# A change to a kernel

A Trainium2 kernel in raw Bass. Each change is traced through the code before it is run; then its result is given, and at the end why.

## The inputs

From the reference program:

~~~python
kernel_name = 'mk_seq_preln_d2_jaxref_r4_bf4af1'
~~~

The reference program's inputs, by name, type and shape:

~~~text
L0_attn_x: float32 [8, 512, 256]
L0_attn_W_in: float32 [256, 1024]
L0_attn_conv_k: float32 [4, 256, 512]
L0_attn_conv_b: float32 [512]
L0_attn_W_x: float32 [512, 96]
L0_attn_W_dt: float32 [64, 512]
L0_attn_b_dt: float32 [512]
L0_attn_A_log: float32 [512, 16]
L0_attn_D: float32 [512]
L0_attn_W_out: float32 [512, 256]
L0_ffn_ln1_w: float32 [256]
L0_ffn_ln1_b: float32 [256]
L0_ffn_ln2_w: float32 [256]
L0_ffn_ln2_b: float32 [256]
L0_ffn_conv_w: float32 [256, 1, 3]
L0_ffn_attn_w: float32 [256, 768]
L0_ffn_proj_w: float32 [256, 256]
L0_ffn_router_w: float32 [256, 4]
L0_ffn_expert_wv: float32 [4, 256, 2048]
L0_ffn_expert_proj: float32 [4, 1024, 256]
L1_attn_W_in: float32 [256, 1024]
L1_attn_conv_w: float32 [512, 1, 4]
L1_attn_ln_gamma: float32 [512]
L1_attn_ln_beta: float32 [512]
L1_attn_W_xproj: float32 [512, 33]
L1_attn_A_param: float32 [512, 16]
L1_attn_D: float32 [512]
L1_attn_W_out: float32 [512, 256]
L1_ffn_Wg: float32 [16, 256]
L1_ffn_bias_corr: float32 [16]
L1_ffn_W1: float32 [16, 128, 256]
L1_ffn_W2: float32 [16, 256, 128]
L1_ffn_Ws1: float32 [256, 256]
L1_ffn_Ws2: float32 [256, 256]
~~~

## The kernel

This version passes the check below. Parts that the changes do not touch are left out, as marked.

~~~python
from contextlib import ExitStack
import numpy as np
import concourse.bass as bass
from concourse import mybir
from concourse.alu_op_type import AluOpType as ALU
F32 = mybir.dt.float32
BF16 = mybir.dt.bfloat16
I32 = mybir.dt.int32
ACT = mybir.ActivationFunctionType
AX = mybir.AxisListType
NB = 8
T = 512
# ... lines 13 to 21 left out
    def take(self, shape, dt=F32, parts=128):
        n = int(np.prod(shape))
        w = n if dt == F32 else (n + 1) // 2
        a = self.t[0:parts, self.at:self.at + w]
        self.at += w
        assert self.at <= self.end, (self.at, self.end)
        if dt != F32:
            a = a.bitcast(dt)
        if len(shape) == 2:
            a = a.rearrange("p (a b) -> p a b", b=shape[1])
        elif len(shape) == 3:
            a = a.rearrange("p (a b c) -> p a b c", b=shape[1], c=shape[2])
        return a
# ... lines 35 to 42 left out
class Turns:
    def __init__(self, bufs, sems, before=None):
        self.bufs, self.sems, self.n = bufs, sems, len(bufs)
        self.before = before or [0] * len(bufs)
    def buf(self, use):
        return self.bufs[use % self.n]
    def over(self, use):
        return self.sems[use % self.n], 1
    def done(self, use):
        return self.sems[use % self.n], use // self.n + 1 + self.before[use % self.n]
class Landings:
    def __init__(self, sems, before):
        self.sems, self.n, self.before = sems, len(sems), before
    def over(self, use):
        return self.sems[use % self.n], 16
    def done(self, use):
        return self.sems[use % self.n], 16 * (use // self.n + 1) + self.before[use % self.n]
# ... lines 60 to 118 left out
    def ring(self, bufs, uses, at=0):
        n = len(bufs)
        before = self.free_n[at:at + n]
# ... lines 122 to 125 left out
        before = self.land_n[at:at + n]
# ... lines 127 to 156 left out
class StageA:
    def __init__(self, m):
        self.m = m
        ar = Arena(m.Z, m.LO, m.HI)
# ... lines 161 to 169 left out
        self.rest = ar.take([3, 512])
# ... lines 171 to 186 left out
        self.turned = m.banks[4:6]
# ... lines 188 to 197 left out
        self.uses = first
# ... lines 199 to 214 left out
    def bank(self, *step):
        ring = self.rings[self.RINGS[step[0]]]
        r = self.uses[self.RINGS[step[0]]][step]
        if step[0] in ("conv", "step") and step[1] == 0:
            c = step[2]
            return self.turned[c % 2], ring.over(r), ring.done(r - 2) if c > 1 else None
        if step[:2] == ("lift", 0):
            c = step[2]
            return self.m.banks[7 - c % 2], ring.over(r), ring.done(r - 2) if c > 1 else ring.done(self.uses[1]["flip", 0, 1])
        return ring.buf(r), ring.over(r), ring.done(r - 1) if r else None
    def made(self, *step):
        n = self.RINGS[step[0]]
        return self.s[f"made{n}"], self.uses[n][step] + 1
    def over(self, *step):
        n = self.RINGS[step[0]]
        return self.rings[n].done(self.uses[n][step])
# ... lines 231 to 294 left out
    def walk(self, **do):
        for what, *at in self.steps:
            if what in do:
                do[what](*at)
    def sp(self, e):
# ... lines 300 to 326 left out
        def recall(b):
            e.wait_ge(*self.summed(16 * b + 14))
            if b + 2 < NB:
                e.wait_ge(*self.made("flip", b + 2, 1))
            e.wait_ge(*self.made("step", b + 1, 3))
            e.wait_ge(*self.made("side", b + 1))
            e.wait_ge(s["d_scr"], 16 * (b + 2))
            e.dma_start(self.rest, self.sum(16 * b + 14)).then_inc(s["d_recall"], 16)
        self.walk(spill=spill, fill=fill, recall=recall)
    def pe(self, e):
# ... lines 337 to 347 left out
        def tap(w):
            e.wait_ge(s["win_t"], 3)
            e.wait_ge(s["d_conv"], 64)
            if w == 3:
                e.wait_ge(*self.over("flip", 0, 1))
# ... lines 353 to 359 left out
        def bank(*step):
            o, over, before = self.bank(*step)
            if before:
                e.wait_ge(*before)
            return o
        def flip(b, kb):
# ... lines 366 to 376 left out
        def conv(b, c, i):
            w, k = divmod(i, 2)
            if i == 0:
# ... lines 380 to 383 left out
                for kb in range(2):
                    e.wait_ge(*self.over("flip", b, kb))
# ... lines 386 to 431 left out
        def back(b, c):
# ... lines 433 to 440 left out
        def proj(b, j, q):
            i, k = divmod(q, 4)
            t = 2 * j + i
            if q == 0:
                bank("proj", b, j)
                for c in range(4):
                    e.wait_ge(*self.over("back", b, c))
# ... lines 448 to 467 left out
        self.walk(win=win, tap=tap, flip=flip, lift=lift, conv=conv, mix=mix, mixc=mixc, side=side, step=step, turn=turn, back=back, proj=proj,
                  last_back=last_back, last_proj=last_proj)
    def act(self, e):
# ... lines 471 to 485 left out
        def evac(out, *step, func=ACT.Copy, **kw):
            o, over, before = self.bank(*step)
            e.wait_ge(*self.made(*step))
            e.activation(out, o[0:out.shape[0], :], func, **kw).then_inc(*over)
        def rstd(b):
            e.wait_ge(s["moments"], b + 1)
            act_rstd(e, m, own, self.sb).then_inc(s["rstd"], 1)
        def norm(b):
            s6, mv, r = self.sb
            e.wait_ge(s["nb"], b + 1)
            if b:
                e.wait_ge(*self.made("flip", b - 1, 1))
            if b >= 3:
                e.wait_ge(*self.made("back", b - 3, 3))
# ... lines 500 to 503 left out
        def flipped(b, kb):
            if b:
                e.wait_ge(*self.made("conv", b - 1, 3))
                e.wait_ge(*self.made("lift", b - 1, 3))
            evac(self.n_fm[:, kb, 3:515], "flip", b, kb)
        def lifted(b, c):
            if b >= 2:
                e.wait_ge(*self.made("proj", b - 2, 1))
# ... lines 512 to 530 left out
        def mixed(b):
            if b:
                e.wait_ge(s["d_scr"], 16 * b)
                e.wait_ge(*self.made("step", b - 1, 3))
                e.wait_ge(*self.made("side", b - 1))
            if b >= 2:
                e.wait_ge(*self.made("back", b - 2, 3))
# ... lines 538 to 570 left out
        self.walk(won=won, tapped=tapped, rstd=rstd, norm=norm, flipped=flipped, lifted=lifted, conved=conved, silu=silu, siluc=siluc, mixed=mixed, softh=softh,
                  stepped=stepped, soft=soft, drive=drive, turn=turn)
    def dve(self, e):
# ... lines 574 to 589 left out
        def stats(b):
# ... lines 591 to 595 left out
            dve_stats(e, own, lambda i: m.X[:, 4 * b + i, :], self.sb).then_inc(s["moments"], 1)
        def minus(b):
            s6, mv, r = self.sb
            e.wait_ge(s["rstd"], b + 1)
            e.scalar_tensor_tensor(self.nb, mv[:, :, 0], -1.0, r, ALU.mult, ALU.mult).then_inc(s["nb"], 1)
        def sided(b):
            o, over, before = self.bank("side", b)
            e.wait_ge(*self.made("side", b))
# ... lines 604 to 648 left out
        def first_turn(k):
# ... lines 650 to 652 left out
            if n == 0:
                e.wait_ge(*self.over("side", b))
                if b >= 2:
                    e.wait_ge(*self.made("back", b - 2, 3))
# ... lines 657 to 660 left out
        def gate(b, c):
            y, over, before = self.bank("back", b, c)
            z = self.zs[b % 2][:, c, :]
            e.wait_ge(*self.made("back", b, c))
# ... lines 665 to 669 left out
        def back_to_x(b, j):
            o, over, before = self.bank("proj", b, j)
            e.wait_ge(*self.made("proj", b, j))
# ... lines 673 to 686 left out
        self.walk(won=won, tapped=tapped, stats=stats, minus=minus, sided=sided, clip=clip, cliph=cliph, duh=duh, recur=recur, turn=turn, gate=gate,
                  back_to_x=back_to_x, join=join, last_gate=last_gate, last_x=last_x)
    def pool(self, e):
# ... lines 690 to 720 left out
        def odd(b):
            e.wait_ge(*self.summed(16 * b + 15))
            e.wait_ge(s["d_recall"], 16 * (b + 1))
            e.dma_start(self.rest, self.sum(16 * b + 15), accum_op=ALU.add).then_inc(s["d_rest_odd"], 16)
        self.walk(du=du, fill=fill, add=add, odd=odd)
class Route:
# ... lines 727 to 729 left out
    def __init__(self, m, ar, stage):
# ... lines 731 to 744 left out
        self.s = {n: m.lasting("r_" + n) for n in (
            "d_r", "d_fill", "moments", "rstd", "nb", "nt", "prod", "ob", "posi", "d_rows")}
# ... lines 747 to 752 left out
    def pe_steps(self, e):
        m, s, ring, uses, prod = self.m, self.s, self.b.ring, self.b.uses, self.s["prod"]
        def bank(*step):
            r = uses[step]
            e.wait_ge(*ring.done(r - 2))
            return ring.buf(r)
        def route(b, p):
            if p == 4:
                e.wait_ge(s["nt"], b + 1)
                for kb in range(2):
                    o = bank("route", b, 4, kb)
                    for i in range(4):
                        ins = e.transpose(o[:, i * 128:(i + 1) * 128], self.nt[b][i][:, kb * 128:(kb + 1) * 128], m.ident)
                    ins.then_inc(prod, 1)
            elif p == 6:
                for kb in range(2):
                    e.wait_ge(*ring.done(uses["route", b, 4, kb]))
                e.wait_ge(s["d_r"], 48)
                o = bank("route", b, 6)
# ... lines 772 to 775 left out
                ins.then_inc(prod, 1)
            elif p == 8:
                o = bank("route", b, 8)
# ... lines 779 to 785 left out
                ins.then_inc(prod, 1)
        return route
    def act_steps(self, e):
        m, s, ring, uses, vec = self.m, self.s, self.b.ring, self.b.uses, self.m.vec
        def route(b, p):
            s6, mv, r = self.sb
            if p == 1:
                e.wait_ge(s["moments"], b + 1)
                act_rstd(e, m, m.own["act"], self.sb).then_inc(s["rstd"], 1)
            elif p == 3:
                e.wait_ge(s["nb"], b + 1)
                if b < NB - 1:
                    e.wait_ge(self.b.s["hc"], min(b + 4, NB) + 1)
# ... lines 799 to 804 left out
            elif p == 5:
                if b < NB - 1:
                    e.wait_ge(self.b.s["pj"], 2 * (b + 1))
                for kb in range(2):
                    u = uses["route", b, 4, kb]
                    e.wait_ge(*self.b.made["route", b, 4, kb])
                    e.activation(self.h2[b][:, kb, :], ring.buf(u), ACT.Identity, bias=vec["ln2b"][:, kb:kb + 1],
# ... lines 812 to 820 left out
    def dve_steps(self, e):
        m, s, own, ring, uses = self.m, self.s, self.m.own["dve"], self.b.ring, self.b.uses
        lg, gt, eq, a, ebase = self.lg, self.gt, self.eq, self.rt, self.tab[:, 67:75]
        def route(b, p):
            o, shape = self.oh[:, 4 * b:4 * b + 4, :], [128, 4, 4, 4]
            row, col = lg.unsqueeze(2).to_broadcast(shape), lg.unsqueeze(3).to_broadcast(shape)
            if p == 0:
# ... lines 828 to 831 left out
                dve_stats(e, own, lambda i: m.R2[:, 4 * b + i, :], self.sb).then_inc(s["moments"], 1)
            elif p == 2:
                s6, mv, r = self.sb
                e.wait_ge(s["rstd"], b + 1)
                e.scalar_tensor_tensor(self.nb, mv[:, :, 0], -1.0, r, ALU.mult, ALU.mult).then_inc(s["nb"], 1)
            elif p == 7:
                u = uses["route", b, 6]
                e.wait_ge(*self.b.made["route", b, 6])
                e.tensor_copy(lg.rearrange(FLAT), ring.buf(u)[:, 0:16]).then_inc(*ring.over(u))
                e.wait_ge(*ring.done(u))
# ... lines 842 to 854 left out
            elif p == 9:
                u = uses["route", b, 8]
                bk = ring.buf(u)
                e.wait_ge(*self.b.made["route", b, 8])
# ... lines 859 to 865 left out
                self.run_set = ring.done(u)
# ... lines 867 to 886 left out
            e.indirect_dma_start(self.rows_n, bass.IndirectOffsetOnAxis(ap=self.posi[:, c:c + 1], axis=0),
                                 self.nt[b][p - 10], None).then_inc(s["d_rows"], 16)
        return route
class StageB:
    LAG = 3
    QUADS = 4 * NB
# ... lines 893 to 904 stand in the diff
    def __init__(self, m):
# ... lines 906 to 912 stand in the diff
        self.sel = ar.take([8, 128], BF16, parts=96)
        self.sb, self.sb2 = take_stats(ar), take_stats(ar)
        self.hp, self.hc = ar.take([2, 514]), ar.take([2, 512])
        self.hn = self.hc.rearrange("p a (b c) -> p (a b) c", c=256)
        self.kr = [ar.take([512]) for _ in range(2)]
        self.parts = [ar.take([3, 512], BF16) for _ in range(2)]
        self.stacks = [[ar.take([8, 512], BF16) for _ in range(3)] for _ in range(2)]
        self.vt = [ar.take([4, 16, 32]) for _ in range(2)]
        self.t1 = ar.take([2, 512])
        self.pt = [ar.take([512]) for _ in range(8)]
        self.nm = [ar.take([4, 8]) for _ in range(2)]
        self.rest = ar.take([512])
# ... lines 925 to 927 left out
        self.ys, self.yf = ar.take([4, 128]), ar.take([2, 512])
        self.ubank, self.tbank = m.banks[0:2], m.banks[2:4]
        self.pvb, self.end = m.banks[4], m.banks[5]
        self.route = Route(m, ar, self)
        self.scr = [m.nc.dram_tensor(f"scr{i}", [128, 3, 512], BF16, kind="Internal").ap() for i in range(6)]
# ... lines 933 to 945 stand in the diff
                    self.uses[step + (kb,)] = len(self.uses)
        self.ring = m.ring(m.banks[6:8], len(self.uses))
        self.made, n = {}, {True: 0, False: 0}
        for step in self.uses:
            sort = step[0] == "route"
            n[sort] += 1
            self.made[step] = (self.route.s if sort else self.s)["prod"], n[sort]
# ... lines 953 to 956 left out
        for step in self.steps:
            if step[0] in ("rows", "back", "feature", "project"):
                self.end_use[step] = len(self.end_use)
    def order(self):
        L, N = self.LAG, self.QUADS
        out = []
        for n in range(self.PREP[0][0] - 40, 10 * (N + L + 2)):
# ... lines 964 to 966 left out
            if n == self.EARLY:
                out.append(("load", 0))
            if q % 2 and u == 0 and q > 0:
                out.append(("load", (q + 1) // 2))
            if 0 <= q < N:
                out.append(("most", q, u))
            out += [("fill", i) for i in range(Route.FILLS) if n == 8 + 11 * i // 4]
            if q % 2 == 0 and 0 < q <= N:
                out.extend([("rows", q // 2 - 1)] if u == 0 else [("rowed", q // 2 - 1, u - 1)] if u < 5 else [])
            if 0 <= q - L < N:
                out.append(("weight", q - L, u))
                if u in (5, 9):
                    out.append(("pv", q - L, u // 6))
            t = q - L - 1
            if 0 <= t < N:
                if u in (1, 2, 4, 5):
                    out.append((("pv", t, 2), ("pved", t), (), ("back", t), ("backed", t))[u - 1])
# ... lines 984 to 988 left out
            for x in range(NB):
                out += [(what, x, *rest) for at, *steps in self.PREP if at == n - 40 * (x - 1) for what, *rest in steps]
# ... lines 991 to 993 left out
    def walk(self, **do):
        for what, *at in self.steps:
            if what in do:
                do[what](*at)
# ... lines 998 to 1007 left out
            return [(u, 0, 0)]
        return [(u - 4, 1, 0), (u - 4, 3, 384)] if u < 8 else [(2 * (u - 8), 2, 0), (2 * (u - 8) + 1, 2, 256)]
    def sp(self, e):
        m, d, s = self.m, self.m.d, self.s
        e.dma_start(self.wq, d["wqkv"].rearrange("(k p) m -> p k m", p=128)).then_inc(s["d_w"], 16)
# ... lines 1013 to 1022 stand in the diff
            at = w % 3 + 3 * which
            e.wait_ge(s["p3"], g + 1)
            if w >= 3:
                e.wait_ge(self.d_stack[which][w % 3], 128 * (w // 3))
            e.dma_start(self.scr[at], self.parts[which]).then_inc(self.d_scr[which], 16)
        def load(w):
            if w >= 2 * NB:
                return
            if w >= 3:
                e.wait_ge(s["st"], 20 * (w - 2))
            for which in range(2):
                e.wait_ge(self.d_scr[which], 16 * (w + 1))
                order = (0, 1, 0, 2, 0, 1, 2, 1) if which else (0, 0, 1, 0, 2, 1, 1, 2)
                for row, part in enumerate(order):
# ... lines 1037 to 1043 stand in the diff
            r = self.uses[step]
            if r >= 2:
                e.wait_ge(*ring.done(r - 2))
            return ring.buf(r)
        def flip(b):
            e.wait_ge(s["hn"], b + 1)
            for kb in range(2):
                o = bank("flip", b, kb)
                for i in range(4):
                    ins = e.transpose(o[:, i * 128:(i + 1) * 128], self.hn[:, i, kb * 128:(kb + 1) * 128], ident)
# ... lines 1054 to 1060 stand in the diff
            col = ((j4 // 2) + 2 * (j4 % 2)) * 128
# ... lines 1062 to 1070 stand in the diff
                i = 2 * i2 + j
                for k in range(2):
                    ins = e.matmul(o[:, j * 256:(j + 1) * 256], self.hc[:, k, i * 128:(i + 1) * 128],
                                   self.wq[:, k, 512:768], start=k == 0, stop=k == 1)
            ins.then_inc(s["prod"], 1)
        def stack(which, q):
            g = q // 2
            return self.stacks[which][g % 3]
        def most(q, u):
# ... lines 1080 to 1090 left out
        def rows(g):
            r = self.end_use["rows", g]
# ... lines 1093 to 1097 left out
            ins.then_inc(s["rows"], 1)
        def weight(q, u):
# ... lines 1100 to 1112 left out
        def pv(q, part):
            b = q // 4
            if part == 0:
                if q % 4 == 0:
                    e.wait_ge(*ring.done(self.uses["values", b, 0]))
                    e.wait_ge(*ring.done(self.uses["values", b, 1]))
# ... lines 1119 to 1130 left out
            ins.then_inc(s["pv"], 1)
        def back(q):
            r = self.end_use["back", q]
# ... lines 1134 to 1144 left out
            ins.then_inc(s["yt"], 1)
        def project(b, j):
            r = self.end_use["project", b, j]
            e.wait_ge(s["end"], r)
            for i in (2 * j, 2 * j + 1):
                for k in range(2):
# ... lines 1151 to 1157 stand in the diff
        e.preload_act_table_set(LN_EXP)
        def rstd(b):
            e.wait_ge(s["moments"], 2 * b + 1)
            act_rstd(e, m, own, self.sb).then_inc(s["rstd"], 1)
        def rstd2(b):
            e.wait_ge(s["moments"], 2 * b + 2)
            act_rstd(e, m, own, self.sb2).then_inc(s["rstd"], 1)
        def flipped(b):
            e.wait_ge(s["hc"], b + 1)
            if b >= 4:
                e.wait_ge(*self.made["route", b - 4, 4, 1])
                e.wait_ge(self.route.s["d_rows"], 64 * (b - 3))
            for kb in range(2):
                r = self.uses["flip", b, kb]
                e.wait_ge(*self.made["flip", b, kb])
                e.activation(self.hp[:, kb, 2:514], ring.buf(r), ACT.Identity, bias=vec["ln1b"][:, kb:kb + 1],
# ... lines 1174 to 1180 stand in the diff
        def middle(b, j4):
            g = 4 * b + j4
            e.wait_ge(s["sub"], g + 1)
            e.activation(self.parts[g % 2][:, 1, :], self.kr[g % 2], ACT.Copy).then_inc(s["mid"], 1)
        def valued(b, i2):
            r = self.uses["values", b, i2]
            if i2 == 0 and b >= 2:
                e.wait_ge(s["pv"], 12 * (b - 1))
            e.wait_ge(*self.made["values", b, i2])
            e.activation(self.vt[b % 2][:, 2 * i2:2 * i2 + 2, :, 0:16],
                         ring.buf(r).rearrange("p (a h c) -> p a h c", a=2, c=16), ACT.Copy).then_inc(*ring.over(r))
        def rowed(g, p):
            r, x = self.end_use["rows", g], self.mp[g % 2]
            if p == 0:
                e.wait_ge(s["rows"], g + 1)
# ... lines 1196 to 1198 left out
            elif p == 2:
                e.wait_ge(s["end"], r + 1)
                e.activation(x[32:40, :], self.rest[32:40, :], ACT.Copy).then_inc(s["mmid"], 1)
        def weight(q, u):
            n = 10 * q + u
            if n == 0:
                e.wait_ge(s["ready"], 2)
            e.wait_ge(s["st"], n + 1)
            if n >= 8:
                q0, u0 = divmod(n - 8, 10)
                e.wait_ge(s["pv"], 3 * q0 + (1 if u0 < 4 else 2 if u0 < 8 else 3))
            e.activation(self.pt[n % 8], self.tbank[n % 2], ACT.Exp).then_inc(s["exp"], 1)
        def pved(q):
            e.wait_ge(s["pv"], 3 * q + 3)
# ... lines 1213 to 1215 left out
        def featured(g):
# ... lines 1217 to 1220 left out
            if g % 2 == 0 and g >= 2:
                e.wait_ge(*self.made["route", g // 2 - 1, 6])
            e.activation(self.yf[:, g % 2, :], self.end, ACT.Copy).then_inc(s["end"], 1)
        self.walk(rstd=rstd, rstd2=rstd2, flipped=flipped, high=high, middle=middle, valued=valued, rowed=rowed, weight=weight,
                  pved=pved, featured=featured, route=self.route.act_steps(e))
# ... lines 1226 to 1232 stand in the diff
            e.wait_ge(s["d_sel"], 32)
            for j in range(2):
                ins = e.tensor_copy(self.sel[:, 4 * j:4 * j + 4, :].rearrange(FLAT), self.pt[j][0:96])
            ins.then_inc(s["ready"], 1)
        def stats(b):
            dve_stats(e, own, lambda i: m.X[:, 4 * b + i, :], self.sb).then_inc(s["moments"], 1)
        def norm(b):
            e.wait_ge(s["rstd"], 2 * b + 1)
            dve_normalize(e, lambda i: m.X[:, 4 * b + i, :], lambda i: m.R2[:, 4 * b + i, :],
                          self.sb).then_inc(s["once"], 1)
        def stats2(b):
            e.wait_ge(s["once"], b + 1)
            dve_stats(e, own, lambda i: m.R2[:, 4 * b + i, :], self.sb2).then_inc(s["moments"], 1)
        def norm2(b):
            e.wait_ge(s["rstd"], 2 * b + 2)
            if b:
                e.wait_ge(*self.made["values", b - 1, 1])
            dve_normalize(e, lambda i: m.R2[:, 4 * b + i, :], lambda i: self.hn[:, i, :],
                          self.sb2).then_inc(s["hn"], 1)
        def taps(b, kb):
            w = m.vec["convw"]
            for k in range(2):
                e.wait_ge(*ring.done(self.uses["flip", b, k]))
            o = self.hc[:, kb, :]
# ... lines 1257 to 1259 left out
                                   ALU.add).then_inc(*own.tick())
            e.wait_ge(*own.now())
            ins = e.scalar_tensor_tensor(o, self.hp[:, kb, 2:514], w[:, 3 * kb + 2:3 * kb + 3], o, ALU.mult, ALU.add)
            if kb:
                ins.then_inc(s["hc"], 1)
# ... lines 1265 to 1282 stand in the diff
            if q % 2 == 0 and u == 0 and g >= 2:
                e.wait_ge(s["rows"], g - 1)
            x, nm = self.ubank[n % 2], self.nm[g % 2]
            if n == 0:
                e.wait_ge(s["ready"], 2)
            for h, i, at in self.parts_of(u):
# ... lines 1289 to 1292 left out
        def rowed(g, p):
            x = self.mp[g % 2]
            if p == 1:
# ... lines 1296 to 1298 left out
                e.tensor_tensor(self.rest[32:40, :], self.end[0:8, :], x[0:8, :], ALU.subtract).then_inc(s["end"], 1)
            elif p == 3:
                e.wait_ge(s["mmid"], g + 1)
                e.tensor_tensor(x[64:72, :], self.rest[32:40, :], x[32:40, :], ALU.subtract).then_inc(s["mlow"], 1)
# ... lines 1303 to 1317 left out
        self.walk(consts=consts, stats=stats, norm=norm, stats2=stats2, norm2=norm2, taps=taps, turned=turned, swapped=swapped, most=most,
                  rowed=rowed, backed=backed, projected=projected, route=self.route.dve_steps(e))
    def pool(self, e):
# ... lines 1321 to 1325 left out
        e.memset(self.hp[:, :, 0:2], 0.0).then_inc(s["hc"], 1)
        def rest(b, j4):
            g = 4 * b + j4
            r, p3 = self.kr[g % 2], self.parts[g % 2]
            e.wait_ge(s["hi"], g + 1)
            e.tensor_tensor(r, r, p3[:, 0, :], ALU.subtract).then_inc(s["sub"], 1)
        def low(b, j4):
            g = 4 * b + j4
            r, p3 = self.kr[g % 2], self.parts[g % 2]
            e.wait_ge(s["mid"], g + 1)
            e.tensor_tensor(p3[:, 2, :], r, p3[:, 1, :], ALU.subtract).then_inc(s["p3"], 1)
        def fill(i):
            self.route.fill(e, i)
        self.walk(rest=rest, low=low, fill=fill, route=self.route.pool_steps(e))
class StageC:
    NE, NS = 4, 35
    def __init__(self, m, route):
        self.m, self.route = m, route
        NE, NS, posy = self.NE, self.NS, m.posy
        self.posy, self.pos, self.oh, self.run, self.tab = posy, route.pos, route.oh, route.run, route.tab
        ar = Arena(m.Z, m.MID, m.HI - 1380)
# ... lines 1347 to 1369 left out
        for c in range(NS + 1):
            for what, i in (("ups", c), ("rows", c + 4), ("head", c + 2), ("downs", c - 1),
# ... lines 1372 to 1374 left out
    def walk(self, **do):
        for what, at in self.slots:
            if what in do:
                do[what](at)
    def sp(self, e):
        m, d, s = self.m, self.m.d, self.s
        def load(x):
            e.dma_start(self.wv[:, 4096 * x:4096 * (x + 1)].rearrange("p (k m) -> p k m", k=2),
                        d["L0_ffn_expert_wv"][x].rearrange("(k p) m -> p k m", p=128)).then_inc(self.d_cv, 16)
        for x in range(self.NE):
            load(x)
# ... lines 1386 to 1394 left out
    def pe(self, e):
        m, s, ident = self.m, self.s, self.m.ident
        route = self.route.pe_steps(e)
# ... lines 1398 to 1402 left out
        def head(c):
            e.wait_ge(*self.d_gr.done(c))
# ... lines 1405 to 1441 left out
        self.walk(head=head, ups=ups, flips=flips, downs=downs)
    def act(self, e):
        m, s = self.m, self.s
        route = self.route.act_steps(e)
# ... lines 1446 to 1466 left out
        self.walk(ups=ups, flips=flips, downs=downs)
# ... lines 1468 to 1470 left out
        route = self.route.dve_steps(e)
# ... lines 1472 to 1543 left out
        self.walk(head=head, ups=ups, flips=flips)
    def pool(self, e):
        m, s = self.m, self.s
        route = self.route.pool_steps(e)
# ... lines 1548 to 1551 left out
        def rows(c):
# ... lines 1553 to 1558 left out
        self.walk(rows=rows)
class StageD:
    def __init__(self, m, c):
        self.m, self.c = m, c
        ar = Arena(m.Z, m.LO, m.HI)
# ... lines 1564 to 1588 left out
        self.uses = {}
        for step in self.steps:
            if step[0] in ("flip", "lift", "turnx", "back", "xproj", "rep"):
                self.uses[step] = len(self.uses)
        self.ring = m.ring(m.banks[4:8], len(self.uses))
# ... lines 1594 to 1642 left out
    def walk(self, **do):
        for what, *at in self.steps:
            if what in do:
                do[what](*at)
    def sp(self, e):
        m, d, s = self.m, self.m.d, self.s
        e.dma_start(self.win, d["L1_attn_W_in"].rearrange("(k p) m -> p k m", p=128)).then_inc(s["d_w"], 16)
# ... lines 1650 to 1652 left out
        e.dma_start(self.dcol, d["L1_D"]).then_inc(s["d_w"], 16)
        e.dma_start(self.wxp, d["L1_attn_W_xproj"].rearrange("(k p) m -> p k m", p=128)).then_inc(s["d_w"], 16)
        e.dma_start(self.wout, d["L1_attn_W_out"].rearrange("(k p) m -> p k m", p=128)).then_inc(s["d_w"], 16)
    def pe(self, e):
        m, s, ring, ident = self.m, self.s, self.ring, self.m.ident
        def bank(*step):
            r = self.use(*step)
            if r >= 4:
                e.wait_ge(*ring.done(r - 4))
            return ring.buf(r)
        def flip(b, kb):
# ... lines 1664 to 1667 left out
            ins.then_inc(s["prod"], 1)
        def lift(b, c):
            if b == 0:
                e.wait_ge(s["d_w"], 64)
            for kb in range(2):
                e.wait_ge(*ring.done(self.use("flip", b, kb)))
# ... lines 1674 to 1676 left out
            ins.then_inc(s["prod"], 1)
        def turnx(b, i):
# ... lines 1679 to 1682 left out
            ins.then_inc(s["prod"], 1)
        def back(b, kb):
            for i in range(4):
                e.wait_ge(*ring.done(self.use("turnx", b, i)))
# ... lines 1687 to 1689 left out
            ins.then_inc(s["prod"], 1)
        def xproj(b):
            for kb in range(4):
                e.wait_ge(*ring.done(self.use("back", b, kb)))
# ... lines 1694 to 1698 left out
            ins.then_inc(s["prod"], 1)
        def rep(b):
# ... lines 1701 to 1705 left out
            ins.then_inc(s["prod"], 1)
# ... lines 1707 to 1732 left out
        self.walk(flip=flip, lift=lift, turnx=turnx, back=back, xproj=xproj, rep=rep, sum=sums, turnw=turnw,
                  proj=proj)
    def act(self, e):
        m, s, ring, own, vec = self.m, self.s, self.ring, self.m.own["act"], self.m.vec
# ... lines 1737 to 1743 left out
        def evac(out, *step, func=ACT.Copy, **kw):
            r = self.use(*step)
            e.wait_ge(s["prod"], r + 1)
            e.activation(out, ring.buf(r), func, **kw).then_inc(*ring.over(r))
        def rstd(b):
            e.wait_ge(s["moments"], 2 * b + 1)
            act_rstd(e, m, own, self.sb).then_inc(s["rstd"], 1)
        def flipped(b, kb):
            evac(self.nf[:, kb, :], "flip", b, kb)
        def lifted(b, c):
            if c < 4:
                if b:
                    e.wait_ge(s["prod"], self.use("back", b - 1, 3) + 1)
                evac(self.xp[:, c, 3:515], "lift", b, c)
        def silu(b):
            e.wait_ge(s["conv"], 4 * b + 4)
            e.activation(self.xc, self.xc, ACT.Silu).then_inc(s["xc"], 1)
            for c in range(4, 8):
                e.wait_ge(*ring.done(self.use("lift", b, c)))
            e.activation(self.z, self.z, ACT.Silu).then_inc(s["gate"], 1)
            e.preload_act_table_set(LN_EXP)
        def rstd2(b):
            e.wait_ge(s["moments"], 2 * b + 2)
            act_rstd(e, m, own, self.sb2).then_inc(s["rstd"], 1)
# ... lines 1768 to 1770 left out
        def soft(b):
            e.wait_ge(*ring.done(self.use("xproj", b)))
            if b:
                e.wait_ge(s["prod"], self.use("rep", b - 1) + 1)
# ... lines 1775 to 1792 left out
        self.walk(decay=decay, rstd=rstd, flipped=flipped, lifted=lifted, silu=silu, rstd2=rstd2, xf=xf,
                  soft=soft, grow=grow, wout=wout)
    def dve(self, e):
        m, s, ring, own, vec = self.m, self.s, self.ring, self.m.own["dve"], self.m.vec
# ... lines 1797 to 1804 left out
        def bound(b):
# ... lines 1806 to 1809 left out
            e.wait_ge(s["d_w"], 64)
        def stats(b):
            for i in range(4 * b, 4 * b + 4):
                e.wait_ge(*self.d_gy.done(i))
            if b:
                e.wait_ge(s["nt"], b)
            dve_stats(e, own, lambda i: m.X[:, 4 * b + i, :], self.sb).then_inc(s["moments"], 1)
        def taps(b, c):
            w = vec["conv1"]
            e.wait_ge(*ring.done(self.use("lift", b, c)))
            if b:
                e.wait_ge(s["zx"], b)
                e.wait_ge(s["prod"], self.use("xproj", b - 1) + 1)
# ... lines 1823 to 1829 left out
        def lifted(b, c):
# ... lines 1831 to 1835 left out
            e.wait_ge(s["prod"], r + 1)
            e.tensor_copy(self.z[:, c - 4, :], ring.buf(r)).then_inc(*ring.over(r))
        def stats2(b):
            for i in range(4):
                e.wait_ge(s["prod"], self.use("turnx", b, i) + 1)
            dve_stats(e, own, lambda i: ring.buf(self.use("turnx", b, i)), self.sb2).then_inc(s["moments"], 1)
        def xn(b, i):
            s6, mv, r = self.sb2
            e.wait_ge(s["rstd"], 2 * b + 2)
# ... lines 1845 to 1847 left out
        def pj(b):
            u = self.use("xproj", b)
            e.wait_ge(s["prod"], u + 1)
            if b:
                e.wait_ge(s["raw"], b)
                e.wait_ge(s["prod"], self.use("rep", b - 1) + 1)
            e.tensor_copy(self.pj.rearrange(FLAT), ring.buf(u)[:, 0:132]).then_inc(*ring.over(u))
            e.wait_ge(*ring.done(u))
# ... lines 1856 to 1860 left out
        def scalars(b):
            u = self.use("rep", b)
            x = ring.buf(u)[:, 0:272].rearrange("p (a c) -> p a c", c=17)
            e.wait_ge(s["prod"], u + 1)
# ... lines 1865 to 1888 left out
        self.walk(consts=consts, bound=bound, stats=stats, lifted=lifted, taps=taps, stats2=stats2, xn=xn, pj=pj, clip=clip, scalars=scalars,
                  scale=scale, gate=gate, acc=acc)
    def pool(self, e):
        m, s, ring = self.m, self.s, self.ring
        e.memset(self.xp[:, :, 0:3], 0.0).then_inc(s["pads"], 1)
        def fetch(b):
            for i in range(4 * b, 4 * b + 4):
                if i >= 4:
                    e.wait_ge(*self.d_gy.done(i - 4))
# ... lines 1898 to 1902 left out
        def zx(b):
# ... lines 1904 to 1906 left out
            for kb in range(4):
                e.wait_ge(*ring.done(self.use("back", b, kb)))
                ins = e.tensor_tensor(self.zx[b % 2][:, kb, :], self.xf[:, kb, :], self.z[:, kb, :], ALU.mult)
            ins.then_inc(s["zx"], 1)
        def scale(u):
            b, v = divmod(u, 16)
            i, j = divmod(v, 4)
            e.wait_ge(*ring.done(self.use("rep", b)))
# ... lines 1915 to 1920 left out
        def norm(b):
            s6, mv, r = self.sb
            e.wait_ge(s["rstd"], 2 * b + 1)
            if b:
                e.wait_ge(s["prod"], self.use("flip", b - 1, 1) + 1)
# ... lines 1926 to 1928 left out
        self.walk(fetch=fetch, zx=zx, scale=scale, norm=norm)
class StageE:
# ... lines 1931 to 1943 left out
        ar = Arena(m.Z, m.LO, m.HI)
# ... lines 1945 to 2008 left out
        uses, self.uses, self.hid, self.dnx, self.read = 0, {}, {}, {}, {}
# ... lines 2010 to 2025 left out
        self.ring = m.ring(m.banks[6:8], uses)
# ... lines 2027 to 2055 left out
        for n, step in enumerate(self.dense(7)):
# ... lines 2057 to 2060 left out
    def walk(self, steps, do):
        for what, *at in steps:
            if what in do:
                do[what](*at)
# ... lines 2065 to 2068 left out
    def bank(self, e, *use):
        r = self.uses[use] if len(use) > 1 else self.uses[use[0]]
        if r >= 2:
            e.wait_ge(*self.ring.done(r - 2))
        return self.ring.buf(r)
    def sp(self, e):
        m, d, s = self.m, self.m.d, self.s
        e.dma_start(self.wg, d["Wg_t"].rearrange("(k p) m -> p k m", p=128)).then_inc(s["d_w"], 16)
        e.dma_start(self.bias, d["bias"].partition_broadcast(128)).then_inc(s["d_w"], 16)
        e.dma_start(self.tab, d["tabe"]).then_inc(s["d_w"], 16)
        e.dma_start(self.dest, d["dest"]).then_inc(s["d_w"], 16)
        e.dma_start(self.upf, d["upper"]).then_inc(s["d_w"], 16)
        e.dma_start(self.ws1, d["Ws1_t"].rearrange("(k p) m -> p k m", p=128)).then_inc(s["d_w"], 16)
        e.dma_start(self.ws2, d["Ws2_t"].rearrange("(k p) m -> p k m", p=128)).then_inc(s["d_w"], 16)
# ... lines 2083 to 2129 left out
    def pe(self, e):
        m, s, ring, ident = self.m, self.s, self.ring, self.m.ident
        def flip(b):
            e.wait_ge(s["nt"], self.k(b) + 1)
            for kb in range(2):
# ... lines 2135 to 2138 left out
                ins.then_inc(s["prod"], 1)
        def logits(b):
            nf = self.nfb(b)
            if b == 0:
                e.wait_ge(s["d_w"], 112)
            for kb in range(2):
                e.wait_ge(*ring.done(self.uses["flip", b, kb]))
# ... lines 2146 to 2150 left out
            ins.then_inc(s["prod"], 1)
        def places(b):
            o = self.bank(e, "places", b, 0)
            if b == 0:
                e.wait_ge(s["ready"], 1)
# ... lines 2156 to 2162 left out
            ins.then_inc(s["prod"], 1)
        def table():
# ... lines 2165 to 2167 left out
            e.transpose(o[0:1, 128:256], self.col[:, 1:2], ident).then_inc(s["prod"], 1)
        def hidden(b, j):
# ... lines 2170 to 2174 left out
            if b < self.R and j == 0:
                for kb in range(2):
                    e.wait_ge(*ring.done(self.uses["flip", b, kb]))
# ... lines 2178 to 2201 left out
        def heads(q):
            if q < 2:
                e.wait_ge(*ring.done(self.n_ring - 1))
                e.wait_ge(*ring.done(self.n_ring - 2))
# ... lines 2206 to 2236 left out
    def act(self, e):
        m, s, ring, own = self.m, self.s, self.ring, self.m.own["act"]
        e.preload_act_table_set(LN_EXP)
        def rstd(b):
            e.wait_ge(s["moments"], self.k(b) + 1)
            act_rstd(e, m, own, self.sb).then_inc(s["rstd"], 1)
        def norm(b):
# ... lines 2244 to 2247 left out
            if b == 7:
                e.wait_ge(s["prod"], self.uses["flip", 6, 1] + 1)
# ... lines 2250 to 2257 left out
        def flipped(b):
            if 2 <= b < self.R:
                e.wait_ge(s["up"], self.hid[b - 2, 1] + 1)
            for kb in range(2):
                r = self.uses["flip", b, kb]
                e.wait_ge(s["prod"], r + 1)
                e.activation(self.nfb(b)[:, kb, :], ring.buf(r), ACT.Copy).then_inc(*ring.over(r))
        def sig(b):
            r = self.uses["logits", b, 0]
            e.wait_ge(s["prod"], r + 1)
            if self.k(b):
                e.wait_ge(s["chosen"], self.k(b))
            e.activation(self.sc.rearrange(FLAT), ring.buf(r)[:, 0:64], ACT.Exp, scale=-1.0).then_inc(*ring.over(r))
# ... lines 2271 to 2293 left out
    def dve(self, e):
        m, s, ring, own = self.m, self.s, self.ring, self.m.own["dve"]
# ... lines 2296 to 2300 left out
        def constants():
            e.wait_ge(s["d_w"], 112)
# ... lines 2303 to 2305 left out
            e.tensor_copy(self.run, self.ebase).then_inc(s["ready"], 1)
        def stats(b):
            if self.k(b):
                e.wait_ge(s["nt"], self.k(b))
            dve_stats(e, own, lambda i: m.X[:, 4 * b + i, :], self.sb).then_inc(s["moments"], 1)
        def minus(b):
            s6, mv, r = self.sb
            e.wait_ge(s["rstd"], self.k(b) + 1)
# ... lines 2314 to 2316 left out
        def choose(b):
            sc, ms, gv, oh, tmp = self.sc, self.ms, self.gv, self.oh, self.tmp
            scf, gvf = sc.rearrange(FLAT), gv.rearrange(FLAT)
            e.wait_ge(*ring.done(self.uses["logits", b, 0]))
# ... lines 2321 to 2361 left out
        def spots(b):
            r = self.uses["places", b, 0]
            o = ring.buf(r)
            e.wait_ge(s["prod"], r + 1)
# ... lines 2366 to 2371 left out
        def table():
            e.wait_ge(*ring.done(self.uses["places", R - 1, 0]))
# ... lines 2374 to 2388 left out
            e.wait_ge(s["prod"], r + 1)
            e.tensor_copy(self.slot[0:1, :], ring.buf(r)[0:1, 0:256]).then_inc(*ring.over(r))
            e.wait_ge(*ring.done(r))
# ... lines 2392 to 2408 left out
        def heads(q):
# ... lines 2410 to 2428 left out
        self.walk(self.first, {"stats": stats, "minus": minus, "choose": choose, "spots": spots, "table": table, "down": down})
        self.walk(self.pairs, {"heads": heads, "ups": ups})
        self.walk(self.last, {"down": down, "yadd": yadd})
    def pool(self, e):
        m, s, own = self.m, self.s, self.m.own["pool"]
        e.wait_ge(s["d_w"], 112)
# ... lines 2435 to 2452 left out
        self.walk(self.first, {"spread": spread})
        self.walk(self.pairs, {"downs": downs})
# ... lines 2455 to 2493 left out
def _shape_constants():
    f = np.float32
    eye = np.eye(128, dtype=f)
# ... lines 2497 to 2519 left out
    tabe[:, 16:32] = (6 * 512 + 256) * np.arange(16)
    tabe[:, 32:44] = 256 * np.arange(12)
    tabe[:, 44] = p
    at = np.arange(96)
    dest = (2048 * (at // 16) + 512 * (at // 4 % 4) + at % 4)[None, :] + 4 * p[:, None]
# ... lines 2525 to 2531 stand in the diff
    v = np.asarray(v)
    v = v.reshape(v.shape[0] // 128, 128, -1)
    return np.ascontiguousarray(v.transpose(1, 0, 2)).reshape(128, -1)
def kernel(**inputs):
    import concourse.bacc as _bacc
# ... lines 2537 to 2539 left out
    arrays = {k: np.ascontiguousarray(x[k]) for k in _RAW}
# ... lines 2541 to 2546 left out
    arrays["wqkv"] = np.ascontiguousarray(x["L0_ffn_attn_w"])
    arrays["rows"] = np.stack([x["L1_attn_ln_gamma"], x["L1_attn_ln_beta"], x["L1_attn_D"]])
    arrays["L1_D"] = _cols(x["L1_attn_D"])
    arrays["A_row"] = np.ascontiguousarray(x["L1_attn_A_param"].T)
    arrays["Wg_t"] = np.ascontiguousarray(x["L1_ffn_Wg"].T)
    arrays["W1_t"] = np.ascontiguousarray(x["L1_ffn_W1"].transpose(0, 2, 1))
    arrays["W2_t"] = np.ascontiguousarray(x["L1_ffn_W2"].transpose(0, 2, 1))
    arrays["Ws1_t"] = np.ascontiguousarray(x["L1_ffn_Ws1"].T)
    arrays["Ws2_t"] = np.ascontiguousarray(x["L1_ffn_Ws2"].T)
    arrays["bias"] = np.ascontiguousarray(x["L1_ffn_bias_corr"])
# ... lines 2557 to 2565 left out
~~~

## The check

Each version is built for the chip and then run in the instruction-level simulator with its race detector on. The run must end, and the outputs must be finite and agree with the reference within bounds. A version can fail by a data race, a semaphore race, a deadlock, NaN or inf, wrong values, a read of memory that it has not written, or a refusal by the build. The simulator fills memory that was never written with NaN and refuses most reads of bytes that still belong to an earlier tile.

## Change 1, to the kernel above

~~~diff
--- before.py
+++ after.py
@@ -893,12 +893,12 @@
     PREP = (
         (-12, ("stats",)), (-11, ("rstd",)), (-10, ("norm",)), (-9, ("stats2",)), (-8, ("rstd2",)), (-6, ("norm2",)),
         (-5, ("flip",)), (-4, ("flipped",)), (-3, ("taps", 0)), (-2, ("taps", 1)), (0, ("heads", 0)),
-        (1, ("turned", 0)), (2, ("swap", 0)), (3, ("swapped", 0)), (4, ("high", 0)), (5, ("rest", 0)),
-        (6, ("middle", 0), ("heads", 1)), (7, ("low", 0), ("turned", 1)), (8, ("swap", 1)), (9, ("swapped", 1)),
-        (10, ("high", 1)), (11, ("rest", 1)), (12, ("middle", 1), ("heads", 2)), (13, ("low", 1), ("turned", 2)),
-        (14, ("swap", 2)), (15, ("swapped", 2)), (16, ("high", 2)), (17, ("rest", 2)),
-        (18, ("middle", 2), ("heads", 3)), (19, ("low", 2), ("turned", 3)), (20, ("swap", 3)), (21, ("swapped", 3)),
-        (22, ("high", 3)), (23, ("rest", 3)), (24, ("middle", 3)), (25, ("low", 3)), (32, ("values", 0)),
+        (1, ("turned", 0), ("swap", 0)), (4, ("swapped", 0)), (5, ("high", 0)), (6, ("rest", 0), ("heads", 1)),
+        (7, ("middle", 0), ("turned", 1), ("swap", 1)), (8, ("low", 0)), (10, ("swapped", 1)),
+        (11, ("high", 1)), (12, ("rest", 1), ("heads", 2)), (13, ("middle", 1), ("turned", 2), ("swap", 2)), (14, ("low", 1)),
+        (16, ("swapped", 2)), (17, ("high", 2)), (18, ("rest", 2), ("heads", 3)),
+        (19, ("middle", 2), ("turned", 3), ("swap", 3)), (20, ("low", 2)), (22, ("swapped", 3)),
+        (23, ("high", 3)), (24, ("rest", 3)), (25, ("middle", 3)), (26, ("low", 3)), (32, ("values", 0)),
         (33, ("valued", 0), ("values", 1)), (34, ("valued", 1)))
     EARLY = -26
     CONSTS = -45
@@ -906,7 +906,6 @@
         self.m = m
         ar = Arena(m.Z, m.MID, m.HI)
         self.wq = ar.take([2, 768])
-        self.swap = ar.take([128])
         self.wp = ar.take([2, 256])
         self.cs = ar.take([4, 512])
         self.mask = ar.take([512])
@@ -933,13 +932,13 @@
         self.d_scr = [m.sem(f"b_d_scr_{w}") for w in "qk"]
         self.d_stack = [[m.sem(f"b_d_stack{w}{i}") for i in range(3)] for w in "qk"]
         self.s = {n: m.sem("b_" + n) for n in (
-            "d_w", "d_sel", "ready", "moments", "rstd", "once", "hn", "prod", "hc", "hi", "sub", "mid", "p3",
+            "d_w", "d_sel", "d_ts", "swapped", "ready", "moments", "rstd", "once", "hn", "prod", "hc", "hi", "sub", "mid", "p3",
             "sc", "max", "rows", "mhi", "mrest", "mmid", "mlow", "st", "exp", "pv", "yq", "yb", "ys", "yt", "yf", "pj",
             "end")}
         self.steps = self.order()
         self.uses = {}
         for step in self.steps + [("route", NB - 1, p) for p in range(Route.PIECES)]:
-            if step[0] in ("heads", "swap", "values") or step[0] == "route" and step[2] in (6, 8):
+            if step[0] in ("heads", "values") or step[0] == "route" and step[2] in (6, 8):
                 self.uses[step] = len(self.uses)
             elif step[0] == "flip" or step[0] == "route" and step[2] == 4:
                 for kb in range(2):
@@ -1013,10 +1012,17 @@
         e.dma_start(self.wp, d["L0_ffn_proj_w"].rearrange("(k p) m -> p k m", p=128)).then_inc(s["d_w"], 16)
         e.dma_start(self.cs, d["rope"].rearrange("p (a b) -> p a b", b=512)).then_inc(s["d_w"], 16)
         e.dma_start(self.mask[:, 384:512], d["mask"]).then_inc(s["d_w"], 16)
-        e.dma_start(self.swap, d["swap"]).then_inc(s["d_w"], 16)
         self.route.sp(e)
         for j in range(2):
             e.dma_start(self.pt[j][0:96], d["sel"][:, 512 * j:512 * j + 512]).then_inc(s["d_sel"], 16)
+        def swap(b, j4):
+            g = 4 * b + j4
+            e.wait_ge(*self.ring.done(self.uses["heads", b, j4]))
+            if g >= 2:
+                e.wait_ge(s["p3"], g - 1)
+            halves = [x.rearrange("(a h j) t -> a h j t", h=2, j=8) for x in (self.kr[g % 2], self.t1[:, 1, :])]
+            for h in range(2):
+                e.dma_start(halves[0][:, h], halves[1][:, 1 - h]).then_inc(s["d_ts"], 16)
         def low(b, j4):
             g = 4 * b + j4
             w, which = g // 2, g % 2
@@ -1037,7 +1043,7 @@
                     e.dma_start(self.stacks[which][w % 3][16 * row:16 * row + 16],
                                 self.scr[w % 3 + 3 * which][:, part, :].rearrange("(h j) t -> j h t", j=16)).then_inc(
                                     self.d_stack[which][w % 3], 16)
-        self.walk(low=low, load=load)
+        self.walk(swap=swap, low=low, load=load)
     def pe(self, e):
         m, s, ring, ident = self.m, self.s, self.ring, self.m.ident
         def bank(*step):
@@ -1054,7 +1060,7 @@
                 ins.then_inc(s["prod"], 1)
         def heads(b, j4):
             if b == 0 and j4 == 0:
-                e.wait_ge(s["d_w"], 80)
+                e.wait_ge(s["d_w"], 64)
                 e.wait_ge(s["ready"], 1)
             e.wait_ge(s["hc"], b + 2)
             o = bank("heads", b, j4)
@@ -1062,9 +1068,6 @@
             for k in range(2):
                 ins = e.matmul(o, self.wq[:, k, col:col + 128], self.hc[:, k, :], start=k == 0, stop=k == 1)
             ins.then_inc(s["prod"], 1)
-        def swap(b, j4):
-            e.wait_ge(*ring.done(self.uses["heads", b, j4]))
-            e.matmul(bank("swap", b, j4), self.swap, self.t1[:, 1, :], start=True, stop=True).then_inc(s["prod"], 1)
         def values(b, i2):
             o = bank("values", b, i2)
             for j in range(2):
@@ -1151,7 +1154,7 @@
                     ins = e.matmul(self.end[:, (i % 2) * 256:(i % 2 + 1) * 256], self.yf[:, k, i * 128:(i + 1) * 128],
                                    self.wp[:, k, :], start=k == 0, stop=k == 1)
             ins.then_inc(s["pj"], 1)
-        self.walk(flip=flip, heads=heads, swap=swap, values=values, most=most, rows=rows, weight=weight, pv=pv, back=back,
+        self.walk(flip=flip, heads=heads, values=values, most=most, rows=rows, weight=weight, pv=pv, back=back,
                   feature=feature, project=project, route=self.route.pe_steps(e))
     def act(self, e):
         m, s, ring, own, vec = self.m, self.s, self.ring, self.m.own["act"], self.m.vec
@@ -1174,7 +1177,7 @@
                              scale=vec["ln1w"][:, kb:kb + 1]).then_inc(*ring.over(r))
         def high(b, j4):
             g = 4 * b + j4
-            e.wait_ge(*ring.done(self.uses["swap", b, j4]))
+            e.wait_ge(s["swapped"], g + 1)
             if g >= 2:
                 e.wait_ge(self.d_scr[g % 2], 16 * (g // 2))
             e.activation(self.parts[g % 2][:, 0, :], self.kr[g % 2], ACT.Copy).then_inc(s["hi"], 1)
@@ -1226,7 +1229,7 @@
     def dve(self, e):
         m, s, ring, own = self.m, self.s, self.ring, self.m.own["dve"]
         def consts():
-            e.wait_ge(s["d_w"], 80)
+            e.wait_ge(s["d_w"], 64)
             e.memset(self.mask[:, 0:384], 0.0)
             e.tensor_copy(m.maskb, self.mask[:, 384:512]).then_inc(s["ready"], 1)
             self.route.dve(e)
@@ -1265,18 +1268,16 @@
         def turned(b, j4):
             r = self.uses["heads", b, j4]
             if b or j4:
-                e.wait_ge(*ring.done(self.uses["swap", b - (j4 == 0), (j4 - 1) % 4]))
+                e.wait_ge(s["swapped"], 4 * b + j4)
             e.wait_ge(*self.made["heads", b, j4])
             for j in (1, 0):
                 ins = e.tensor_tensor(self.t1[:, j, :], ring.buf(r), self.cs[:, 2 * (j4 % 2) + j, :], ALU.mult)
             ins.then_inc(*ring.over(r))
         def swapped(b, j4):
-            g, r = 4 * b + j4, self.uses["swap", b, j4]
-            e.wait_ge(*self.made["swap", b, j4])
+            g = 4 * b + j4
+            e.wait_ge(s["d_ts"], 32 * (g + 1))
             e.wait_ge(*ring.done(self.uses["heads", b, j4]))
-            if g >= 2:
-                e.wait_ge(s["p3"], g - 1)
-            e.tensor_tensor(self.kr[g % 2], self.t1[:, 0, :], ring.buf(r), ALU.add).then_inc(*ring.over(r))
+            e.tensor_tensor(self.kr[g % 2], self.t1[:, 0, :], self.kr[g % 2], ALU.add).then_inc(s["swapped"], 1)
         def most(q, u):
             n, g = 10 * q + u, q // 2
             e.wait_ge(s["sc"], n + 1)
@@ -2525,7 +2526,6 @@
     pads = np.zeros((32, 128, 258), f)
     pads.view(np.int32)[:, :, 257] = 4 * 6 * 512 + np.arange(32 * 128).reshape(32, 128)
     return {"tabe": tabe, "dest": dest.astype(np.int32), "pads": pads, "upper": (p[:, None] < p[None, :]).astype(f), "tab": tab, "ident": eye, "mask": mask,
-            "swap": np.ascontiguousarray(eye[p ^ 8]),
             "sel": sel.reshape(96, 4096), "rope": rope.astype(f),
             "tri": np.ascontiguousarray(tri)}, even[:, None], (1 - even)[:, None]
 def _cols(v):
~~~

### Trace

1. Hunks in order.
- PREP: `swap` joins the slot of `turned`; `swapped`, `high`, `rest`, `middle` and `low` move one slot later; `heads` keeps 0, 6, 12, 18.
- Arena: `self.swap` (128 words) goes.
- Semaphores: `d_ts` and `swapped` added. `uses` loses `swap` steps, so the two-bank ring (banks 6, 7) renumbers.
- SP: one `d_w` load less; new `swap` moves `t1[:, 1]` to `kr[g % 2]` by two DMAs; `walk` gains it.
- PE: `d_w` 80 to 64, `swap` matmul gone.
- ACT: `high` waits for `swapped`. DVE: `d_w` 64, `turned` and `swapped` rewritten.
- Host: the `swap` array goes.

2. Constants. Do the counts agree? Loads on `d_w` visible or implied are wq, wp, cs and mask: 4 × 16 = 64. Both waits read 64.

3. Ring renumbering. `self.made` counts steps in `self.uses` order, and PE walks the same order. Removing uses can only move the r - 2 use to an older one, so `ring.done(r - 2)` gets no harder. `heads` is drained by `turned` one slot later, as before.

4. New DMA against its neighbours.
- g = 0: `swap` waits for `ring.done(heads 0,0)`, raised by the j = 0 multiply, the later of the two DVE instructions, so `t1[:, 1]` is issued first on a strict FIFO engine. Each DMA adds 16, so `swapped` waits for 32.
- g = 1: `turned` waits for `swapped` at 1 before rewriting `t1`; that came after `d_ts` at 32, so the DMAs of g = 0 have finished reading. `swap` of g = 1 follows `turned` of g = 1, so its increments cannot fill the count of g = 0. No mixing of increments on `d_ts`.
- g = 2: it overwrites `kr[0]` after `p3` at 1, which is `low` of g = 0; `rest`, `high` and `middle` of g = 0 precede that through `sub`, `hi` and `mid`.
- Last, g = 31: `p3` at 30, `d_ts` at 1024, by the same chain.

5. DVE `swapped` adds `t1[:, 0]` and `kr` into `kr`, in place at the same addresses, SBUF fp32. Legal. `high` waits for `swapped` at g + 1, which covers the write.

6. The DMA's access pattern. `"(a h j) t -> a h j t"` with `[:, h]` gives dims a (8, step 16 partitions), j (8, step 1 partition), t (512), on both SBUF sides. The Trainium skill's DMA page says that an SBUF-side pattern whose non-leading dim steps whole partitions builds, runs and mis-addresses, because the partition comes from dim 0 alone. On the chip, j = 1 would leave the row of the tensor. Whether this simulator follows that or reads the flat pattern is not shown. It stays open as a second fault, met when the first `swap` runs.

7. Queue order on SP. SP now walks `swap`, `low` and `load`. Do all waits point to earlier entries of `self.steps`? Slots for block x fall at n = at + 40(x - 1).
- `swap` b, j4 at 1 + 6·j4 needs `turned` in the same slot, listed before it. Its `p3` wait needs `low` of g - 2, at 6·j4 - 4. Earlier.
- `swapped` at 4, 10, 16, 22 needs `swap` at 1, 7, 13, 19. Earlier. `turned` 1 at 7 needs `swapped` 0 at 4. Earlier.
- `load(w)` for w ≥ 1 is at n = 20w - 10. w = 1 needs `low` of g = 3, block 0, at 26 - 40 = -14, before 10. w = 2 needs g = 5, block 1, at 14, before 30. w = 15 needs g = 31, block 7, at 26 + 240 = 266, before 290. These hold.

8. `load(0)` is placed separately: `if n == self.EARLY: out.append(("load", 0))`, with `EARLY = -26` untouched. It waits in its `for which in range(2)` loop for `self.d_scr[which]` at 16 × 1 = 16. `d_scr[1]` is incremented only by the DMA in `low` with g odd, and the first is g = 1, block 0, j4 = 1. Where does that stand now? It was `(13, ("low", 1), ...)`, n = 13 - 40 = -27, one slot before `load(0)`. It is now `(14, ("low", 1))`, n = 14 - 40 = -26: the same slot.

9. Order inside n = -26. In `order`, the `load` append stands above the `for x in range(NB)` line that adds PREP steps. So `self.steps` has `load 0` first, then `low 0 1`. `walk` issues them in that order on one queue. Lines 991-993 are left out, so a later reordering cannot be read; nothing printed suggests one.

10. SP by hand, block 0:
- n = -39: `swap` 0. n = -33: `swap` 1. n = -32: `low` 0, giving `d_scr[0]` = 16. n = -27: `swap` 2.
- n = -26: `load(0)`; which = 0 passes at 16 and issues eight DMAs; which = 1 waits for `d_scr[1]` ≥ 16 and reads 0.
- `low` of g = 1 is behind that wait in SP's stream.

No other printed line increments `d_scr[1]`. SP stops there.

11. Spread of the stop. ACT `high` for g = 3 waits for `d_scr[1]` at 16. `swap` of g = 3 at n = -21 never issues, so `swapped` of g = 3 waits for ever on `d_ts` 128, and DVE stops with it. PE stops later for `stacks`. The cycle depends on no timing.

12. Weighing. The semaphore protocol around `kr` and `t1` is sound. Two faults remain: the partition-stepping DMA pattern, whose treatment by the build or simulator is uncertain, and SP's self-wait at `load(0)`, certain on every schedule if the steps stay in the printed order. The forecast is a deadlock on SP at `d_scr[1]`; the lesser possibility is that the DMA pattern is caught or corrupts data first.

Verdict before the run: it deadlocks (chance of passing: 4 in 100).

### Result

The version was refused by the build.

~~~text
AssertionError: Cannot rearrange SBTensorHandle or PSumTensorHandle across different partitions
  line 2468, in _: g.sp(e)
  line 1046, in sp: self.walk(swap=swap, low=low, load=load)
  line 996, in walk: do[what](*at)
  line 1023, in swap: halves = [x.rearrange("(a h j) t -> a h j t", h=2, j=8) for x in (self.kr[g % 2], self.t1[:, 1, :])]
~~~

## Trying a fix

Step 6 found the pattern: line 1023 splits the partitions of `self.kr[g % 2]` and `self.t1[:, 1, :]`, and `rearrange` refuses that. Sixteen plain slices of 8 partitions supply the exchange, so `d_ts` counts 256 per step. Steps 8 to 10 found the hidden stop, cured by `EARLY = -25`.

~~~diff
--- before.py
+++ after.py
@@ -901,5 +901,5 @@
         (23, ("high", 3)), (24, ("rest", 3)), (25, ("middle", 3)), (26, ("low", 3)), (32, ("values", 0)),
         (33, ("valued", 0), ("values", 1)), (34, ("valued", 1)))
-    EARLY = -26
+    EARLY = -25
     CONSTS = -45
     def __init__(self, m):
@@ -1021,7 +1021,6 @@
             if g >= 2:
                 e.wait_ge(s["p3"], g - 1)
-            halves = [x.rearrange("(a h j) t -> a h j t", h=2, j=8) for x in (self.kr[g % 2], self.t1[:, 1, :])]
-            for h in range(2):
-                e.dma_start(halves[0][:, h], halves[1][:, 1 - h]).then_inc(s["d_ts"], 16)
+            for p in range(0, 128, 8):
+                e.dma_start(self.kr[g % 2][p:p + 8], self.t1[p ^ 8:(p ^ 8) + 8, 1, :]).then_inc(s["d_ts"], 16)
         def low(b, j4):
             g = 4 * b + j4
@@ -1276,5 +1275,5 @@
         def swapped(b, j4):
             g = 4 * b + j4
-            e.wait_ge(s["d_ts"], 32 * (g + 1))
+            e.wait_ge(s["d_ts"], 256 * (g + 1))
             e.wait_ge(*ring.done(self.uses["heads", b, j4]))
             e.tensor_tensor(self.kr[g % 2], self.t1[:, 0, :], self.kr[g % 2], ALU.add).then_inc(s["swapped"], 1)
~~~

Each slice steps one partition row and the sixteen cover all 128 rows once, with `p ^ 8` as the source. `load 0` now follows `low 0 1` in SP's queue. New risks are `d_ts` reaching 8192 at g = 31 and tiles that moved down 128 words when `self.swap` went, which could meet the range that `StageC` reserves by `m.HI - 1380`. The allocations of `Route` are left out, so that risk stays open. A pass is more likely than not. Chance of passing: 70 in 100.

The patched version passed the check.

The pass confirms that slices of dim 0 are accepted, and that `d_ts` up to 8192 and the layout without `self.swap` raise nothing here. The patched version was not run on a chip. The patch cures the fault for the check and keeps the exchange on DMAs, at sixteen per group where the change had two. The move of `EARLY` was not run alone, so the stall it answers is recounted from the code, not proven by a run.

## Why change 1 failed

The deciding rule comes from the message: an SBUF handle may not be rearranged across partitions. The Trainium skill's SBUF and DMA pages hold that an operand's partitions come from dim 0 alone. The DMA page says that such a view "Builds and runs but mis-addresses"; this rearrange was refused earlier than that. Before the change the exchange was a matmul with `self.swap`, so no SBUF view had to split its partitions.

`EARLY` concerns a separate fault that the failing build never reached: on one in-order queue, a wait must not stand ahead of the entry without which its count cannot be reached.

On a chip. The build refuses this version, so no program exists and nothing reaches a chip.

The trace in hindsight. Step 6 had the right line and the dim 0 rule, then left it open as "Whether this simulator follows that or reads the flat pattern is not shown". It assumed that the view gets built at all. Step 12 then ranked it below the stall, though the view is made while the engine streams are still being written, and a deadlock needs them finished. The printed code gave a hint: the existing `"(h j) t -> j h t"` splits dim 0 of `self.scr`, a DRAM tensor, while `take` leaves `p` whole in every SBUF rearrange.

The stall of steps 8 to 10 recounts correctly from the printed lines, but no run reached it. Step 11 is right that DVE would stop at `swapped` of g = 3, but not about where ACT and PE would stop. `high` of g = 3 waits for `swapped` at 4 before it reaches its `d_scr[1]` wait. PE would stop in `flip` of block 1 at n = -5, on `hn` at 2, because `norm2` of block 1 stands behind DVE's stop; `most`, which needs the stacks, comes only at n = 0. In step 7, the slot `6·j4 - 4` for `low` of g - 2 holds only for j4 = 2 and 3. For j4 = 0 and 1 that `low` belongs to the block before and stands at -20 and -14, which is still earlier. The patched version does not have it: `EARLY = -25` puts `load` one slot after `low` of g = 1.

To carry over. When a change moves a partition permutation from a matmul into DMAs, check that every SBUF view leaves the partition axis whole and only slices it, and rank a refusal at view construction before any fault that needs the engine streams to run.
